# A change to a kernel

A Trainium2 kernel in raw Bass. Each change is traced through the code before it is run; then its result is given, and at the end why.

## The inputs

From the reference program:

~~~python
kernel_name = 'mk_early_fusion_d1_tok_img1024_r4_052d98'
~~~

The reference program's inputs, by name, type and shape:

~~~text
x: float32 [64, 3, 96, 96]
txt: float32 [64, 77, 256]
L0_tok_pixel_masks: float32 [4, 1, 168, 168]
L0_tok_conv_w: float32 [256, 3, 14, 14]
L0_tok_class_emb: float32 [256]
L0_tok_la_ln_q_g: float32 [256]
L0_tok_la_ln_q_b: float32 [256]
L0_tok_la_wq: float32 [256, 256]
L0_tok_la_ln_kv_g: float32 [256]
L0_tok_la_ln_kv_b: float32 [256]
L0_tok_la_wkv: float32 [256, 512]
L0_tok_la_proj_w: float32 [256, 256]
L0_tok_la_proj_b: float32 [256]
L0_tok_ga_ln_q_g: float32 [256]
L0_tok_ga_ln_q_b: float32 [256]
L0_tok_ga_wq: float32 [256, 256]
L0_tok_ga_ln_kv_g: float32 [256]
L0_tok_ga_ln_kv_b: float32 [256]
L0_tok_ga_wkv: float32 [256, 512]
L0_tok_ga_proj_w: float32 [256, 256]
L0_tok_ga_proj_b: float32 [256]
L0_tok_mod_w: float32 [256, 256]
L0_tok_mod_b: float32 [256]
L0_attn_ln_g: float32 [256]
L0_attn_ln_b: float32 [256]
L0_attn_w_qkv: float32 [256, 768]
L0_attn_b_qkv: float32 [768]
L0_attn_w_rel: float32 [16, 16]
L0_attn_w_out: float32 [256, 256]
L0_attn_b_out: float32 [256]
L0_ffn_expert_weights: float32 [2048, 2]
L0_ffn_expert_indices: int32 [2048, 2]
L0_ffn_w1_A: float32 [512, 256]
L0_ffn_w1_B: float32 [512, 1024]
L0_ffn_w2_A: float32 [512, 1024]
L0_ffn_w2_B: float32 [512, 256]
~~~

## The kernel

This version passes the check below. Parts that the changes do not touch are left out, as marked.

~~~python
from contextlib import ExitStack
import numpy as np
import concourse.bass as bass
from concourse import mybir
F32, I32 = mybir.dt.float32, mybir.dt.int32
ALU = mybir.AluOpType
ACT = mybir.ActivationFunctionType
X = mybir.AxisListType.X
NB, CIN, IMG = 64, 3, 96
C = 256
PS, CS, WIN = 14, 3, 2
NW = CS * CS
HW = WIN * WIN
TXT, T = 77, 82
H8, DH8 = 8, 32
NH, HD = 16, 16
HG, NT = 4, 4
GW = HG * T
NE, RANK, FF, TOPK = 8, 64, 1024, 2
NTOK = 2048
NTILE = 39
NSLOT = 48
EPS = 1e-5
PIX = CIN * PS * PS
PCH = 128
H_LOADS = ((0, 3), (3, 20), (20, 30), (30, 41))
class Semaphores:
    def __init__(self, nc, ctx):
        self.nc, self.ctx, self.made = nc, ctx, {}
    def __getitem__(self, name):
        if name not in self.made:
            self.made[name] = self.ctx.enter_context(self.nc.semaphore(name))
        return self.made[name]
def row(ap, parts):
    return ap.rearrange("(a n) -> a n", a=1).to_broadcast([parts, ap.shape[0]])
def tokenizer_block(nc, S, I, R, big, wqkv, cols, pout, cout, ident_all):
    NN = NTOK // 128 * TOPK
    HB = NB // 2
    GROUPS = ((0, 1), (1, 4), (4, 9), (9, 13), (13, 18))
# ... lines 40 to 57 left out
    with ExitStack() as ctx:
        def sb(name, shape, dt=F32):
            return ctx.enter_context(nc.sbuf_tensor(name, shape, dt))
        patches = big[0:PCH, 0:18 * 5 * 128].rearrange("p (n q t) -> p n q t", n=18, q=5)
        H = big[:, 0:NB * T // 128 * C].rearrange("p (n c) -> p n c", c=C)
# ... lines 63 to 83 left out
        PS8 = [ctx.enter_context(nc.psum_tensor(f"tk_ps{i}", [128, 512], F32)) for i in range(8)]
# ... lines 85 to 96 left out
        def gain(k, c):
            return cols[:, 4 * k + c:4 * k + c + 1]
        def shift(k):
            return cols[:, 4 * k + 2:4 * k + 4]
        def stat_of(item):
            kind, h, k = item
            return {"kv": 10 * h + 1 + k, "q": 10 * h, "lg": 20 + h, "gq": 22}[kind]
        block = ctx.enter_context(nc.Block())
        @block.sync
        def _(sp):
            sp.dma_start(ei[:].rearrange("p (n k) -> p n k", k=TOPK),
                         I["ff_expert_indices"].rearrange("(n p) k -> p n k", p=128)).then_inc(S["r_in"], 16)
            sp.dma_start(ew[:].rearrange("p (n k) -> p n k", k=TOPK),
                         I["ff_expert_weights"].rearrange("(n p) k -> p n k", p=128)).then_inc(S["r_in"], 16)
            sp.dma_start(steps[:], I["steps"]).then_inc(S["r_in"], 16)
# ... lines 112 to 148 left out
        def _(pool):
            pool.memset(mhalf[:], -0.5).then_inc(S["mhalf_set"], 1)
            pool.wait_ge(S["mhalf_set"], 1)
            def rstd(n):
                first, last = rs_order[n][0], rs_order[n][-1]
                a, b = stat_of(first), stat_of(last) + 1
                pool.wait_ge(S["mv_ready"], mv_count[last])
                pool.tensor_scalar(rs[:, a:b], mv[:, a:b, 1], EPS, 1.0, ALU.add, ALU.mult).then_inc(S["vareps"], 1)
                pool.wait_ge(S["vareps"], n + 1)
                pool.tensor_tensor(rs[:, a:b], rs[:, a:b], mhalf[:, 0:b - a], ALU.pow).then_inc(S["rs_ready"], 1)
            def add_patch(h, k):
                pool.wait_ge(S["pe_ready"], 9 * h + k + 1)
                if k > 1:
                    pool.wait_ge(S["red_sum"], 8 * h + k - 1)
                pool.tensor_tensor(red[:, h, :], pe[:, 0, :] if k == 1 else red[:, h, :], pe[:, k, :], ALU.add).then_inc(S["red_sum"], 1)
            def residual(h):
                pool.wait_ge(S["prw_in"], 16 * 7)
                pool.wait_ge(S["red_ready"], h + 1)
                pool.tensor_tensor(lout[:, h, :], red[:, h, :], pj_row[:], ALU.add).then_inc(S["res_row"], 1)
            def list_entries(lo, hi):
                for n in range(lo, hi):
                    pool.indirect_dma_start(out=slots, out_offset=bass.IndirectOffsetOnAxis(addri[:, n:n + 1], 0),
                                            in_=entry[:, n:n + 1], in_offset=None).then_inc(S["r_listed"], 16)
            rstd(0)
            for k in range(1, NW):
# ... lines 174 to 215 left out
            def shift_rows(k, w, cols_, dst):
                for c in range(2):
                    mm = te.matmul(dst, shiftb[:, k, c, :], w[:, c, cols_], start=(c == 0), stop=(c == 1))
                return mm
            def xnT(n):
                te.wait_ge(S["xn_ready"], n + 1)
                if n == 0:
                    te.wait_ge(S["ident_in"], 48)
                if n >= 2:
                    te.wait_ge(S["xT_ready"], n - 1)
                for c in range(2):
                    mm = te.transpose(PS8[2 + n % 2][:, c * 128:c * 128 + 128], xn[:, n % 2, c * 128:c * 128 + 128], ident_all[:])
                mm.then_inc(S["xT_ps"], 1)
# ... lines 229 to 255 left out
            def turn_agg(h):
                te.wait_ge(S["agg_ready"], h + 1)
                if h == 0:
                    te.wait_ge(S["shift_rows"], 4)
                else:
                    te.wait_ge(S["cout_ready"], 1)
                for c in range(2):
                    mm = te.transpose(PS8[4][:, c * 128:c * 128 + 128], agg[:, c * 128:c * 128 + 128], ident_all[:])
                mm.then_inc(S["tail_ps"], 1)
            def local_out(h):
                te.wait_ge(S["tail_act"], 4 * h + 1)
                te.wait_ge(S["prw_in"], 16 * 7)
                if h == 1:
                    te.wait_ge(S["tail_act"], 4)
                for c in range(2):
                    mm = te.matmul(PS8[5][:, 0:C], aggT[:, c, :], wpj[:, c, :], start=(c == 0), stop=(c == 1))
                mm.then_inc(S["tail_ps"], 1)
            def turn_lout(h):
                te.wait_ge(S["lout_ready"], h + 1)
                for c in range(2):
                    mm = te.transpose(PS8[4][:, c * 128:c * 128 + 128], lout[:, h, c * 128:c * 128 + 128], ident_all[:])
                mm.then_inc(S["tail_ps"], 1)
            def patch_out(h):
                te.wait_ge(S["tail_act"], 4 * h + 2)
                for c in range(2):
                    mm = te.matmul(PS8[5][:, 0:C], loutT[:, c, :], wmod[:, c, :], start=(c == 0), stop=(c == 1))
                mm.then_inc(S["tail_ps"], 1)
            def turn_weights(h):
                te.wait_ge(S["sg_ready"], h + 1)
                te.transpose(PS8[4][:, 0:H8], sg[:], ident_all[0:H8, 0:H8]).then_inc(S["tail_ps"], 1)
            def global_sum(h):
                te.wait_ge(S["prodg_ready"], h + 1)
                te.wait_ge(S["pout_ready"], h + 1)
                for c in range(2):
                    mm = te.matmul(PS8[5][:, c * HB:c * HB + HB], gv[:, c * 128:c * 128 + 128], sel[:], start=True, stop=True)
                mm.then_inc(S["tail_ps"], 1)
            def class_out(h):
                te.wait_ge(S["tail_act"], 4 * h + 4)
                for c in range(2):
                    mm = te.matmul(PS8[4][0:HB, 0:C], gaggT[:, c, :], gwpj[:, c, :], start=(c == 0), stop=(c == 1))
                mm.then_inc(S["tail_ps"], 1)
# ... lines 297 to 361 left out
            def copy_pe(n):
                act.wait_ge(S["conv_done"], n + 1)
                if n >= 9:
                    act.wait_ge(S["xn_ready"], place["kv", 0, n - 9] + 1)
                    act.wait_ge(S["red_sum"], 8)
                act.activation(pe[:, n % 9, :], PS8[n % 2][:, 0:C], ACT.Copy).then_inc(S["pe_ready"], 1)
            def copy_xT(n):
                act.wait_ge(S["xT_ps"], n + 1)
                if n >= 2:
                    act.wait_ge(S["proj_ps"], n - 1)
                act.activation(xT[:, n % 2, :, :], PS8[2 + n % 2][:, 0:256].rearrange("p (c t) -> p c t", c=2), ACT.Copy).then_inc(S["xT_ready"], 1)
            def copy_v(n):
                if items[n][0] != "kv":
                    return
                h, k = items[n][1:]
                act.wait_ge(S["proj_ps"], n + 1)
                if h == 1:
                    act.wait_ge(S["agg_ready"], 1)
                act.activation(kv[:, k, C:2 * C], PS8[n % 2][:, 0:C], ACT.Copy).then_inc(S["v_read"], 1)
            def exponent(h):
                act.wait_ge(S["sc_shifted"], h + 1)
                act.activation(sc[:], sc[:], ACT.Exp).then_inc(S["sc_exp"], 1)
            def copy_aggT(h):
                act.wait_ge(S["tail_ps"], 7 * h + 1)
                act.activation(aggT[:], PS8[4][:, 0:256].rearrange("p (c t) -> p c t", c=2), ACT.Copy).then_inc(S["tail_act"], 1)
            def copy_loutT(h):
                act.wait_ge(S["tail_ps"], 7 * h + 3)
                act.activation(loutT[:], PS8[4][:, 0:256].rearrange("p (c t) -> p c t", c=2), ACT.Copy).then_inc(S["tail_act"], 1)
            def global_exponent(h):
                act.wait_ge(S["sg_shifted"], h + 1)
                act.activation(sg[:], sg[:], ACT.Exp).then_inc(S["tail_act"], 1)
            def copy_gaggT(h):
                act.wait_ge(S["tail_ps"], 7 * h + 6)
                act.activation(gaggT[:], PS8[5][:, 0:2 * HB].rearrange("p (c b) -> p c b", c=2), ACT.Copy).then_inc(S["tail_act"], 1)
# ... lines 396 to 446 left out
        def _(v):
            def rchain(ins):
                rchain.n += 1
                ins.then_inc(S["r_step"], 1)
                v.wait_ge(S["r_step"], rchain.n)
# ... lines 452 to 459 left out
            for e in range(NE):
                ins = v.tensor_scalar(hit[:, e, :], ec[:], float(e), None, ALU.is_equal)
            ins.then_inc(S["r_hit"], 1)
            v.wait_ge(S["r_ps"], 1)
# ... lines 464 to 472 left out
            rchain(v.tensor_reduce(tef[:], past[:], X, ALU.add))
            rchain(v.tensor_scalar(tef[:], tef[:], float(NE - 1), None, ALU.min))
            rchain(v.tensor_copy(R["tile_expert"][:], tef[:]))
            rchain(v.tensor_tensor(base[:], tend[:], ntile[:], ALU.subtract))
            rchain(v.tensor_scalar(base[:], base[:], 128.0, None, ALU.mult))
            rchain(v.tensor_tensor(rank, upto, total, ALU.subtract))
            rchain(v.tensor_tensor(rank, rank, PS8[5][:, 0:NE * NN].rearrange("p (e n) -> p e n", e=NE), ALU.add))
# ... lines 480 to 483 left out
            rchain(v.tensor_copy(posi[:], pos[:]))
            v.tensor_scalar(ti[:], posi[:], 7, None, ALU.logical_shift_right)
            rchain(v.tensor_scalar(pi[:], posi[:], 127, None, ALU.bitwise_and))
            v.tensor_copy(tf[:], ti[:])
            rchain(v.tensor_copy(pf[:], pi[:]))
            rchain(v.scalar_tensor_tensor(out=addr[:], in0=pf[:], scalar=float(NSLOT), in1=tf[:], op0=ALU.mult, op1=ALU.add))
            v.tensor_copy(addri[:], addr[:]).then_inc(S["r_addr"], 1)
            def chain(ins):
                chain.n += 1
                ins.then_inc(S["tk_step"], 1)
                v.wait_ge(S["tk_step"], chain.n)
            chain.n = 0
            def statistics(item, src):
                k = stat_of(item)
                chain(v.bn_stats(stats[:, k, :], src))
                v.bn_aggr(mv[:, k, :], stats[:, k, :]).then_inc(S["mv_ready"], 1)
            def patch_stats(n):
                v.wait_ge(S["pe_ready"], n + 1)
                statistics(("kv", n // 9, n % 9), pe[:, n % 9, :])
            def mean_patch(h):
                v.wait_ge(S["red_sum"], 8 * h + 8)
                v.tensor_scalar(red[:, h, :], red[:, h, :], 1.0 / NW, None, ALU.mult).then_inc(S["red_ready"], 1)
                v.wait_ge(S["red_ready"], h + 1)
                statistics(("q", h, 0), red[:, h, :])
            def normalise(n):
                kind, h, k = items[n]
                src = {"kv": pe[:, k, :], "q": red[:, h, :], "gq": cls[:], "lg": lout[:, h, :]}[kind]
                m = stat_of(items[n])
                v.wait_ge(S["rs_ready"], rs_count[items[n]])
                if n >= 2:
                    v.wait_ge(S["xT_ps"], n - 1)
                v.tensor_scalar(xn[:, n % 2, :], src, mv[:, m, 0:1], rs[:, m:m + 1], ALU.subtract, ALU.mult).then_inc(S["xn_ready"], 1)
            def consume(n):
# ... lines 517 to 525 left out
                else:
                    if h == 1:
                        v.wait_ge(S["tail_ps"], 5)
                        v.wait_ge(S["tail_ps"], 6)
                    v.tensor_scalar(sg[:], bank[0:H8, C:C + 128], bs[:], None, ALU.add)
                    v.tensor_tensor(gv[:], bank[:, 0:C], gbv_row[:], ALU.add).then_inc(S["proj_read"], 1)
                v.wait_ge(S["proj_read"], n + 1)
            def dots(k):
                chain(v.tensor_tensor(kv[:, k, 0:C], kv[:, k, 0:C], qv[:], ALU.mult))
                chain(v.tensor_reduce(sc[:, k, :], kv[:, k, 0:C].rearrange("p (h d) -> p h d", h=H8), X, ALU.add))
            def softmax_shift():
                chain(v.tensor_scalar(sc[:], sc[:], float(C) ** -0.5, None, ALU.mult))
                chain(v.tensor_reduce(sx[:], sc[:].rearrange("p n h -> p h n"), X, ALU.max))
                v.tensor_tensor(sc[:], sc[:], sx[:].unsqueeze(1).to_broadcast([128, NW, H8]), ALU.subtract).then_inc(S["sc_shifted"], 1)
            def softmax_divide(h):
                v.wait_ge(S["sc_exp"], h + 1)
                chain(v.tensor_reduce(ssum[:], sc[:].rearrange("p n h -> p h n"), X, ALU.add))
                chain(v.reciprocal(rsum[:], ssum[:]))
                chain(v.tensor_tensor(sc[:], sc[:], rsum[:].unsqueeze(1).to_broadcast([128, NW, H8]), ALU.mult))
            def weigh(h):
                v.wait_ge(S["v_read"], NW * (h + 1))
                vals = kv[:, :, C:2 * C].rearrange("p n (h d) -> p n h d", h=H8)
                chain(v.tensor_tensor(vals, vals, sc[:].unsqueeze(3).to_broadcast([128, NW, H8, DH8]), ALU.mult))
            def window_sum(h):
                if h == 1:
                    v.wait_ge(S["tail_ps"], 1)
                vals = kv[:, :, C:2 * C]
                chain(v.tensor_tensor(vals[:, 0:4, :], vals[:, 0:4, :], vals[:, 4:8, :], ALU.add))
                chain(v.tensor_tensor(vals[:, 0:2, :], vals[:, 0:2, :], vals[:, 2:4, :], ALU.add))
                chain(v.tensor_tensor(vals[:, 0, :], vals[:, 0, :], vals[:, 1, :], ALU.add))
                chain(v.tensor_tensor(agg[:], vals[:, 0, :], vals[:, 8, :], ALU.add))
                v.tensor_tensor(agg[:], agg[:], bkv_row[:, C:2 * C], ALU.add).then_inc(S["agg_ready"], 1)
            def local_residual(h):
                v.wait_ge(S["tail_ps"], 7 * h + 2)
                v.wait_ge(S["res_row"], h + 1)
                v.tensor_tensor(lout[:, h, :], lout[:, h, :], PS8[5][:, 0:C], ALU.add).then_inc(S["lout_ready"], 1)
                v.wait_ge(S["lout_ready"], h + 1)
            def patch_row(h):
                v.wait_ge(S["tail_ps"], 7 * h + 4)
                v.tensor_tensor(pout[:, h, :], PS8[5][:, 0:C], mod_row[:], ALU.add).then_inc(S["pout_ready"], 1)
            def global_shift(h):
                s3 = sg[:].rearrange("p (w b) -> p w b", w=HW)
                chain(v.tensor_reduce(sgx[:], s3.rearrange("p w b -> p b w"), X, ALU.max))
                v.tensor_tensor(s3, s3, sgx[:].unsqueeze(1).to_broadcast([H8, HW, HB]), ALU.subtract).then_inc(S["sg_shifted"], 1)
            def global_divide(h):
                s3 = sg[:].rearrange("p (w b) -> p w b", w=HW)
                v.wait_ge(S["tail_act"], 4 * h + 3)
                chain(v.tensor_reduce(sgs[:], s3.rearrange("p w b -> p b w"), X, ALU.add))
                chain(v.reciprocal(sgr[:], sgs[:]))
                v.tensor_tensor(s3, s3, sgr[:].unsqueeze(1).to_broadcast([H8, HW, HB]), ALU.mult).then_inc(S["sg_ready"], 1)
            def global_weigh(h):
                v.wait_ge(S["tail_ps"], 7 * h + 5)
                g3 = gv[:].rearrange("p (h d) -> p h d", h=H8)
                v.tensor_tensor(g3, g3, PS8[4][:, 0:H8].unsqueeze(2).to_broadcast([128, H8, DH8]), ALU.mult).then_inc(S["prodg_ready"], 1)
            def class_row(h):
                v.wait_ge(S["tail_ps"], 7 * h + 7)
                v.tensor_tensor(cout[:, h, :], PS8[4][0:HB, 0:C], cls_row[:], ALU.add).then_inc(S["cout_ready"], 1)
# ... lines 583 to 631 left out
            normalise(12)
            chain(v.tensor_scalar(wgs0[:], wgs0[:], float(C) ** -0.5, None, ALU.mult))
            v.sem_inc(S["wgs_ready"], 1)
            for c in range(2):
                ins = v.tensor_scalar(wgs[:, c, :], wgs0[:, c, :], gain(3, c), None, ALU.mult)
            ins.then_inc(S["wgs_ready"], 1)
            mean_patch(1)
# ... lines 639 to 677 left out
            v.wait_ge(S["r_list_in"], 16)
            rchain(v.tensor_scalar(lst[:], R["slot_entry"][:], NTOK * TOPK - 1, None, ALU.min))
            rchain(v.tensor_scalar(R["slot_token"][:], lst[:], 1, None, ALU.logical_shift_right))
def attention_block(nc, S, I, A, W, H, ident_all, out):
    NTL = NB * T // 128
    NQ = NB // 4
    QT = 4 * T
    RH, RA, RV = 1024, 512, 3
# ... lines 686 to 688 left out
    def turned(b):
        return [n for n in range(NTL) if turn_at[n] == b]
    def projected(b):
        return [n for n in range(NTL) if last_of[n] == b - 3]
# ... lines 693 to 695 left out
    def valued(b):
        return [n for n in range(NTL) if first_of[n] == b + 1]
    def pieces(lo, size, ring):
        a = lo % ring
        first = min(size, ring - a)
        return [(a, 0, first)] + ([(0, first, size - first)] if first < size else [])
# ... lines 702 to 713 left out
    with ExitStack() as ctx:
        def sb(name, shape, dt=F32):
            return ctx.enter_context(nc.sbuf_tensor(name, shape, dt))
# ... lines 717 to 737 left out
        psS = ctx.enter_context(nc.psum_tensor("psS", [128, HG, 512], F32))
        psQ = ctx.enter_context(nc.psum_tensor("psQ", [128, 3, 512], F32))
        psO = ctx.enter_context(nc.psum_tensor("psO", [128, 512], F32))
        tokens = out.rearrange("b t c -> (b t) c")
        def bank(use):
            return psQ[:, place[use] % 3, :]
# ... lines 744 to 777 left out
            def prepare(n):
                pool.wait_ge(S["a_mv_ready"], n + 1)
                pool.tensor_scalar(rst[:, n % 4:n % 4 + 1], mv[:, n % 4, 1:2], 1.0 + EPS, EPS * EPS, ALU.mult, ALU.add).then_inc(S["a_var"], 1)
                pool.wait_ge(S["a_var"], n + 1)
                pool.tensor_tensor(rst[:, n % 4:n % 4 + 1], rst[:, n % 4:n % 4 + 1], mhalf[:], ALU.pow).then_inc(S["a_rst"], 1)
                pool.wait_ge(S["a_rst"], n + 1)
                if n >= 3:
                    pool.wait_ge(S["xT_done"], n - 2)
                pool.tensor_scalar(xh[:, n % 3, :], H[:, n, :], mv[:, n % 4, 0:1], rst[:, n % 4:n % 4 + 1],
                                   ALU.subtract, ALU.mult).then_inc(S["xh_ready"], 1)
            def add_row(n):
                pool.wait_ge(S["out_row_ready"], 1)
                pool.wait_ge(S["xh_ready"], n + 1)
                pool.tensor_tensor(H[:, n, :], H[:, n, :], out_row[:], ALU.add).then_inc(S["h_rowed"], 1)
            def add_project(n):
                pool.wait_ge(S["psQ_act"], by_act["project", n])
                pool.wait_ge(S["h_rowed"], n + 1)
                pool.tensor_tensor(H[:, n, :], H[:, n, :], po[:, n % 2, :], ALU.add).then_inc(S["res_ready"], 1)
# ... lines 796 to 814 left out
            def free(use):
                k = place[use]
                if k >= 3:
                    before = uses[k - 3]
                    if before[0] == "qk":
                        te.wait_ge(S["psQ_dve"], by_dve[before])
                    elif before[0] == "turn":
                        te.wait_ge(S["probT_ready"], before[1] + 1)
                    else:
                        te.wait_ge(S["psQ_act"], by_act[before])
            def xT(n):
                te.wait_ge(S["xh_ready"], n + 1)
                free(("xT", n))
                for c in range(2):
                    mm = te.transpose(bank(("xT", n))[:, 128 * c:128 * c + 128], xh[:, n % 3, 128 * c:128 * c + 128], ident_all[:])
                mm.then_inc(S["xT_done"], 1)
            def qk(q, j):
                te.wait_ge(S["psQ_act"], by_act["xT", tiles_of[q]])
                free(("qk", 4 * q + j))
                for a, lo, size in pieces(QT * q, QT, RH):
                    for c in range(2):
                        mm = te.matmul(bank(("qk", 4 * q + j))[:, lo:lo + size], wqkv[:, c, 128 * j:128 * j + 128], hT[:, c, a:a + size],
                                       start=(c == 0), stop=(c == 1))
                mm.then_inc(S["qk_done"], 1)
            def val(n):
                te.wait_ge(S["psQ_act"], by_act["xT", n])
                free(("val", n))
                a = 128 * n % RH
                for c in range(2):
                    mm = te.matmul(bank(("val", n))[:, 0:C], hT[:, c, a:a + 128], wv[:, c, :], start=(c == 0), stop=(c == 1))
                mm.then_inc(S["val_done"], 1)
            def scores(b):
                te.wait_ge(S["psQ_dve"], by_dve["qk", 4 * (b // 4) + 3])
                te.wait_ge(S["shifted"], 2 * b)
                par, cols = b // 4 % 2, slice(T * (b % 4), T * (b % 4) + T)
                for t in range(2):
                    for a in range(2):
                        s = (2 * t + a) * T
                        for g in range(HG):
                            rows = slice(32 * g, 32 * g + 32)
                            mm = te.matmul(psS[0:T, g, s:s + T], qT[rows, par, a, t, cols], kT[rows, par, a, t, cols],
                                           start=True, stop=True)
                mm.then_inc(S["scores_done"], 1)
            def turn(b, g):
                te.wait_ge(S["prob_ready"], 2 * b + g // 2 + 1)
                free(("turn", 4 * b + g))
                for s in range(4):
                    mm = te.transpose(bank(("turn", 4 * b + g))[0:T, s * T:s * T + T], prob[:, b % 2, g, s, :], ident_all[0:T, 0:T])
                mm.then_inc(S["turn_done"], 1)
            def weigh(b):
                te.wait_ge(S["probT_ready"], 4 * b + 4)
                te.wait_ge(S["v_in%d" % (b % 4)], 16 * v_pieces[b])
                if b == 0:
                    te.wait_ge(S["out_row_ready"], 1)
                te.wait_ge(S["attT_ready"], b)
                for h in range(NH):
                    k, s = h % 4, h // 4
                    mm = te.matmul(psO[32 * k:32 * k + 32, s * T:s * T + T], vv[:, b % 4, h, :],
                                   probT[:, b % 2, h % 8 // 2, 2 * (h // 8) + h % 2, :], start=True, stop=True, tile_position=(0, 32 * k))
                mm.then_inc(S["weigh_done"], 1)
            def turn_back(b):
                te.wait_ge(S["oT_ready"], b + 1)
                for s in range(4):
                    mm = te.transpose(psO[0:T, s * 128:s * 128 + 128], oT[:, s, :], ident_all[:])
                mm.then_inc(S["back_done"], 1)
            def turn_att(b):
                te.wait_ge(S["att_ready"], b + 1)
                for c in range(2):
                    mm = te.transpose(psO[:, c * T:c * T + T], att[:, 8 * c:8 * c + 8, :].rearrange("p h d -> p (h d)"), ident_all[0:T, 0:T])
                mm.then_inc(S["attT_ps"], 1)
            def project(n):
                te.wait_ge(S["attT_ready"], last_of[n] + 1)
                free(("project", n))
                a = 128 * n % RA
                for c in range(2):
                    mm = te.matmul(bank(("project", n))[:, 0:C], attT[:, c, a:a + 128], wout[:, c, :], start=(c == 0), stop=(c == 1))
                mm.then_inc(S["project_done"], 1)
# ... lines 892 to 926 left out
            def copy_xT(n):
                act.wait_ge(S["xT_done"], n + 1)
                gone, a = n - RH // 128, 128 * n % RH
                if gone >= 0:
                    act.wait_ge(S["val_done"], gone + 1)
                    act.wait_ge(S["qk_done"], 4 * ((128 * gone + 127) // QT + 1))
                act.activation(hT[:, :, a:a + 128], bank(("xT", n))[:, 0:256].rearrange("p (c t) -> p c t", c=2),
                               ACT.Copy).then_inc(S["psQ_act"], 1)
            def copy_val(n):
                act.wait_ge(S["val_done"], n + 1)
                if n >= RV:
                    for k in range(first_of[n - RV], last_of[n - RV] + 1):
                        act.wait_ge(S["v_in%d" % (k % 4)], 16 * v_pieces[k])
                act.activation(vs[:, n % RV, :, 0:HD], bank(("val", n))[:, 0:C].rearrange("p (h d) -> p h d", h=NH),
                               ACT.Copy).then_inc(S["psQ_act"], 1)
            def copy_oT(b):
                act.wait_ge(S["weigh_done"], b + 1)
                act.activation(oT[:].rearrange("p s t -> p (s t)"), psO[:, 0:4 * T], ACT.Copy).then_inc(S["oT_ready"], 1)
            def copy_attT(b):
                act.wait_ge(S["attT_ps"], b + 1)
                done = (T * b + T - RA + 127) // 128
                if done > 0:
                    act.wait_ge(S["project_done"], done)
                for a, lo, size in pieces(T * b, T, RA):
                    ins = act.activation(attT[:, :, a:a + size], psO[:, 0:2 * T].rearrange("p (c t) -> p c t", c=2)[:, :, lo:lo + size], ACT.Copy)
                ins.then_inc(S["attT_ready"], 1)
            def copy_project(n):
                act.wait_ge(S["project_done"], n + 1)
                if n >= 2:
                    act.wait_ge(S["res_ready"], n - 1)
                act.activation(po[:, n % 2, :], bank(("project", n))[:, 0:C], ACT.Copy).then_inc(S["psQ_act"], 1)
            def exponent(b, half):
                act.wait_ge(S["shifted"], 2 * b + half + 1)
                act.activation(prob[:, b % 2, 2 * half:2 * half + 2, :, :], prob[:, b % 2, 2 * half:2 * half + 2, :, :],
                               ACT.Exp).then_inc(S["prob_ready"], 1)
            def copy_probT(b, g):
                act.wait_ge(S["turn_done"], 4 * b + g + 1)
                if g == 0 and b >= 2:
                    act.wait_ge(S["weigh_done"], b - 1)
                act.activation(probT[:, b % 2, g, :, :].rearrange("p s t -> p (s t)"), bank(("turn", 4 * b + g))[0:T, 0:4 * T],
                               ACT.Copy).then_inc(S["probT_ready"], 1)
            for n in range(3):
                copy_xT(n)
            act.wait_ge(S["vv_ones"], 1)
            copy_val(0)
            for n in range(3, 6):
                copy_xT(n)
            for b in range(NB + 3):
                if 0 <= b - 2 < NB:
                    copy_oT(b - 2)
                if 0 <= b - 1 < NB:
                    copy_probT(b - 1, 0)
                for n in turned(b):
                    copy_xT(n)
                for n in valued(b):
                    copy_val(n)
                if 0 <= b - 1 < NB:
                    copy_probT(b - 1, 1)
                if b < NB:
                    exponent(b, 0)
                for n in projected(b):
                    copy_project(n)
                if 0 <= b - 1 < NB:
                    copy_probT(b - 1, 2)
                if b < NB:
                    exponent(b, 1)
                if 0 <= b - 1 < NB:
                    copy_probT(b - 1, 3)
                if 0 <= b - 2 < NB:
                    copy_attT(b - 2)
        @block.vector
        def _(v):
            def normal_stats(n):
                if n >= 4:
                    v.wait_ge(S["xh_ready"], n - 3)
                v.wait_ge(S["h_in%d" % sum(n >= lo for lo, _ in H_LOADS[1:])], 16)
                v.bn_stats(stats[:, n % 2, :], H[:, n, :]).then_inc(S["a_st"], 1)
                v.wait_ge(S["a_st"], n + 1)
                v.bn_aggr(mv[:, n % 4, :], stats[:, n % 2, :]).then_inc(S["a_mv_ready"], 1)
            def read_qk(q, j):
                v.wait_ge(S["qk_done"], 4 * q + j + 1)
                if q >= 2:
                    v.wait_ge(S["scores_done"], 4 * (q - 1))
                dst, scal, add, t = (qT, ownq, qadd, j) if j < 2 else (kT, own, kadd, j - 2)
                for a in range(2):
                    ins = v.scalar_tensor_tensor(out=dst[:, q % 2, a, t, :].rearrange("p (b t) -> p b t", b=4),
                                                 in0=bank(("qk", 4 * q + j))[:, 0:QT].rearrange("p (b t) -> p b t", b=4),
                                                 scalar=scal[:, a:a + 1], in1=add[:, a, t, :].unsqueeze(1).to_broadcast([128, 4, T]),
                                                 op0=ALU.mult, op1=ALU.add)
                ins.then_inc(S["psQ_dve"], 1)
            def shift(b, half):
                v.wait_ge(S["scores_done"], b + 1)
                if b >= 2:
                    v.wait_ge(S["turn_done"], 4 * (b - 1))
                s4 = psS[0:T, 2 * half:2 * half + 2, 0:4 * T].rearrange("p g (s t) -> p g s t", s=4)
                v.tensor_reduce(mx[:, half, :, :], s4, X, ALU.max).then_inc(S["max_ready"], 1)
                v.wait_ge(S["max_ready"], 2 * b + half + 1)
                v.tensor_tensor(prob[:, b % 2, 2 * half:2 * half + 2, :, :], s4,
                                mx[:, half, :, :].unsqueeze(3).to_broadcast([T, 2, 4, T]), ALU.subtract).then_inc(S["shifted"], 1)
            def normalise(b):
                v.wait_ge(S["back_done"], b + 1)
                v.wait_ge(S["attT_ps"], b)
                o3 = psO[0:T, :].rearrange("p (h e) -> p h e", h=NH)
                v.reciprocal(rden[:], o3[:, :, HD:HD + 1]).then_inc(S["rden_ready"], 1)
                v.wait_ge(S["rden_ready"], b + 1)
                v.tensor_tensor(att[:], o3[:, :, 0:HD], rden[:].to_broadcast([T, NH, HD]), ALU.mult).then_inc(S["att_ready"], 1)
            v.tensor_copy(bvb[:], bqkv[:, 4:6].unsqueeze(2).to_broadcast([128, 2, 128])).then_inc(S["bvb_ready"], 1)
            for n in range(3):
                normal_stats(n)
            v.wait_ge(S["a_w_in"], 16 * 7)
            v.tensor_scalar(ownq[:], own[:], float(HD) ** -0.5, None, ALU.mult).then_inc(S["a_step"], 1)
            v.wait_ge(S["a_step"], 1)
            for a in range(2):
                v.tensor_scalar(bown[:, a, 0:2], bqkv[:, 0:2], ownq[:, a:a + 1], None, ALU.mult)
                ins = v.tensor_scalar(bown[:, a, 2:4], bqkv[:, 2:4], own[:, a:a + 1], None, ALU.mult)
            ins.then_inc(S["a_step"], 1)
            v.wait_ge(S["a_step"], 2)
            for a in range(2):
                for t in range(2):
                    v.tensor_scalar(qadd[:, a, t, :], qrel[:, a, :], bown[:, a, t:t + 1], None, ALU.add)
                    ins = v.tensor_scalar(kadd[:, a, t, :], kt0[:, a, :], wrel[:, a, t, 0:1], bown[:, a, 2 + t:3 + t], ALU.mult, ALU.add)
            ins.then_inc(S["a_step"], 1)
            v.wait_ge(S["a_step"], 3)
            for a in range(2):
                for t in range(2):
                    ins = v.scalar_tensor_tensor(out=kadd[:, a, t, :], in0=kt1[:, a, :], scalar=wrel[:, a, t, 1:2], in1=kadd[:, a, t, :],
                                                 op0=ALU.mult, op1=ALU.add)
            ins.then_inc(S["a_step"], 1)
            v.wait_ge(S["a_step"], 4)
            v.wait_ge(S["out_row_ps"], 1)
            v.tensor_tensor(out_row[:], out_row[:], psO[:, 0:C], ALU.add).then_inc(S["out_row_ready"], 1)
            for j in range(4):
                read_qk(0, j)
            early = [n for n in range(NTL) if turn_at[n] - 2 < 0]
            for n in early[3:]:
                normal_stats(n)
            read_qk(1, 0)
            for b in range(NB + 3):
                if b < NB:
                    shift(b, 0)
                    shift(b, 1)
                if 0 <= b - 2 < NB:
                    normalise(b - 2)
                for n in turned(b + 2):
                    if n not in early:
                        normal_stats(n)
                if (b + 1) // 4 + 1 < NQ:
                    read_qk((b + 1) // 4 + 1, (b + 1) % 4)
def expert_block(nc, S, I, R, W, H, ident_all, out):
    NTL, NF, U = NTOK // 128, FF // 128, 4
    with ExitStack() as ctx:
        def sb(name, shape, dt=F32):
            return ctx.enter_context(nc.sbuf_tensor(name, shape, dt))
        w1aT, w1b, w2aT = W["w1aT"], W["w1b"], W["w2aT"]
        w2b = sb("w2b", [128, NE, C])
        w2bs = sb("w2bs", [128, 4, C])
        w1as = sb("w1as", [128, 3, 2, 2 * RANK]); w1bs = sb("w1bs", [128, 2, FF // 2]); w2as = sb("w2as", [128, 2, NF, RANK])
        xin = sb("xin", [128, 16, C]); xn = sb("f_xn", [128, 2, C]); xT = sb("f_xT", [128, 2, 2, 128])
        stats = sb("f_stats", [128, 4, 6]); mv = sb("f_mv", [128, 8, 2]); rs = sb("f_rs", [128, 8]); mhalf = sb("f_mhalf", [128, 4])
        t1T = sb("t1T", [128, 2, 128]); hT = sb("f_hT", [128, 2, NF, 128])
        t2 = sb("t2", [128, 2, 128]); yv = sb("yv", [128, 4, C])
        xg = H[:, 0:NTL, :]
        NHI = (NB * T // 128 - NTL) // TOPK
        yg_lo = H[:, NTL:NTL + TOPK * NHI, :].rearrange("p (n k) c -> p n k c", k=TOPK)
        yg_hi = sb("yg_hi", [128, NTL - NHI, TOPK, C])
        def yg(n, k):
            return yg_lo[:, n, k, :] if n < NHI else yg_hi[:, n - NHI, k, :]
        def yg_two(n):
            return yg_lo[:, n:n + 2, :, :] if n < NHI else yg_hi[:, n - NHI:n - NHI + 2, :, :]
        psX = ctx.enter_context(nc.psum_tensor("psX", [128, 512], F32))
        psT1 = ctx.enter_context(nc.psum_tensor("psT1", [128, 512], F32))
        psH = ctx.enter_context(nc.psum_tensor("psH", [128, 2, 2, 512], F32))
        psT2 = ctx.enter_context(nc.psum_tensor("psT2", [128, 512], F32))
        psY = ctx.enter_context(nc.psum_tensor("psY", [128, 512], F32))
        tokens = out.rearrange("b t c -> (b t) c")
        texp = R["tile_expert"]
        block = ctx.enter_context(nc.Block())
        @block.sync
        def _(sp):
            for half in range(2):
                sp.dma_start(w2b[RANK * half:RANK * half + RANK, :, :],
                             I["ff_w2_B"].rearrange("(e r) c -> r e c", r=RANK)).then_inc(S["w2b_in"], 16)
            for u in range(U):
                sp.wait_ge(S["y_sent%d" % u], 16 * len(range(u, NTILE, U)))
            rows = R["rows"][0:NTOK * TOPK, :].rearrange("(n p k) c -> p n k c", p=128, k=TOPK)
            for n in range(0, NTL, 2):
                sp.dma_start(yg_two(n), rows[:, n:n + 2, :, :]).then_inc(S["yg_in%d" % (n // 2)], 16)
            for n in range(0, NTL, 2):
                sp.wait_ge(S["res_even"], n // 2 + 1)
                sp.wait_ge(S["res_odd"], n // 2 + 1)
                sp.dma_start(tokens[n * 128:(n + 2) * 128, :].rearrange("(n p) c -> p n c", p=128), xg[:, n:n + 2, :]).then_inc(S["res_out"], 16)
            sp.wait_ge(S["res_out"], 16 * NTL // 2)
        @block.gpsimd
        def _(pool):
            pool.memset(mhalf[:], -0.5).then_inc(S["f_consts"], 1)
            def gather(j):
                if j >= 16:
                    pool.wait_ge(S["f_xn_ready"], j - 15)
                pool.indirect_dma_start(out=xin[:, j % 16, :], out_offset=None, in_=tokens[0:NTOK, :],
                                        in_offset=bass.IndirectOffsetOnAxis(R["slot_token"][:, j:j + 1], 0)
                                        ).then_inc(S["xin%d" % (j // 4 % 4)], 16)
            def rstd(j):
                a, b = j % 8, j % 8 + min(4, NTILE - j)
                pool.wait_ge(S["f_vareps"], j // 4 + 1)
                if j == 0:
                    pool.wait_ge(S["f_consts"], 1)
                pool.tensor_tensor(rs[:, a:b], rs[:, a:b], mhalf[:, 0:b - a], ALU.pow).then_inc(S["f_rs_ready"], 1)
            def scatter(j):
                pool.wait_ge(S["y_ready"], j + 1)
                pool.indirect_dma_start(out=R["rows"], out_offset=bass.IndirectOffsetOnAxis(R["slot_entry"][:, j:j + 1], 0),
                                        in_=yv[:, j % 4, :], in_offset=None).then_inc(S["y_sent%d" % (j % 4)], 16)
            for j in range(4):
                gather(j)
            rstd(0)
            for j in range(4, 8):
                gather(j)
            rstd(4)
            for j in range(8, 12):
                gather(j)
            for j in range(NTILE):
                if j + 12 < NTILE:
                    gather(j + 12)
                if j % 4 == 0 and j + 8 < NTILE:
                    rstd(j + 8)
                if j >= 2:
                    scatter(j - 2)
            scatter(NTILE - 2)
            scatter(NTILE - 1)
            for n in range(1, NTL, 2):
                pool.wait_ge(S["first_added"], n + 1)
                pool.wait_ge(S["second_weighed"], n + 1)
                pool.tensor_tensor(xg[:, n, :], xg[:, n, :], yg(n, 1), ALU.add).then_inc(S["res_odd"], 1)
        @block.tensor
        def _(te):
            def A(j):
                te.wait_ge(S["f_xn_ready"], j + 1)
                if j >= 1:
                    te.wait_ge(S["f_xT_ready"], j)
                for c in range(2):
                    mm = te.transpose(psX[:, c * 128:c * 128 + 128], xn[:, j % 2, c * 128:c * 128 + 128], ident_all[:])
                mm.then_inc(S["f_xT_ps"], 1)
            def B(j):
                te.wait_ge(S["f_xT_ready"], j + 1)
                te.wait_ge(S["w1as_ready"], j + 1)
                if j >= 1:
                    te.wait_ge(S["t1_ready"], j)
                for c in range(2):
                    mm = te.matmul(psT1[:, 0:128], w1as[:, j % 3, c, :], xT[:, j % 2, c, :], start=(c == 0), stop=(c == 1))
                mm.then_inc(S["t1_ps"], 1)
            def hidden(j):
                te.wait_ge(S["t1_ready"], j + 1)
                te.wait_ge(S["w1bs_ready"], j + 1)
                if j >= 2:
                    te.wait_ge(S["gelu_ready"], j - 1)
                for f in range(NF // 2):
                    for half in range(2):
                        rows = slice(RANK * half, RANK * half + RANK)
                        mm = te.matmul(psH[:, j % 2, half, f * 128:f * 128 + 128], w1bs[rows, j % 2, f * 128:f * 128 + 128],
                                       t1T[rows, j % 2, :], start=True, stop=True)
                mm.then_inc(S["h_ps"], 1)
            def D(j):
                te.wait_ge(S["gelu_ready"], j + 1)
                te.wait_ge(S["w2as_ready"], j + 1)
                if j >= 1:
                    te.wait_ge(S["t2_ready"], j)
                for f in range(NF // 2):
                    for half in range(2):
                        mm = te.matmul(psT2[RANK * half:RANK * half + RANK, 0:128], w2as[:, j % 2, f + 4 * half, :], hT[:, j % 2, f + 4 * half, :],
                                       start=(f == 0), stop=(f == NF // 2 - 1))
                mm.then_inc(S["t2_ps"], 1)
            def Y(j):
                te.wait_ge(S["t2_ready"], j + 1)
                te.wait_ge(S["w2bs_ready"], j + 1)
                if j >= 1:
                    te.wait_ge(S["y_ready"], j)
                te.matmul(psY[:, 0:C], t2[:, j % 2, :], w2bs[:, j % 2, :],
                          start=True, stop=True).then_inc(S["y_ps"], 1)
            A(0)
            B(0)
            A(1)
            B(1)
            A(2)
            hidden(0)
            B(2)
            A(3)
            for j in range(NTILE):
                if j + 1 < NTILE:
                    hidden(j + 1)
                D(j)
                if j + 3 < NTILE:
                    B(j + 3)
                if j >= 1:
                    Y(j - 1)
                if j + 4 < NTILE:
                    A(j + 4)
            Y(NTILE - 1)
        @block.scalar
        def _(act):
            def copy_xT(j):
                act.wait_ge(S["f_xT_ps"], j + 1)
                if j >= 2:
                    act.wait_ge(S["t1_ps"], j - 1)
                act.activation(xT[:, j % 2, :, :], psX[:, 0:256].rearrange("p (c t) -> p c t", c=2), ACT.Copy).then_inc(S["f_xT_ready"], 1)
            def copy_t1(j):
                act.wait_ge(S["t1_ps"], j + 1)
                if j >= 2:
                    act.wait_ge(S["h_ps"], j - 1)
                act.activation(t1T[:, j % 2, :], psT1[:, 0:128], ACT.Copy).then_inc(S["t1_ready"], 1)
            def gelu(j):
                act.wait_ge(S["h_ps"], j + 1)
                if j >= 2:
                    act.wait_ge(S["t2_ps"], j - 1)
                act.activation(hT[:, j % 2, :, :], psH[:, j % 2, :, :].rearrange("p h (f t) -> p (h f) t", f=4),
                               ACT.Gelu).then_inc(S["gelu_ready"], 1)
            def copy_y(j):
                act.wait_ge(S["y_ps"], j + 1)
                if j >= 4:
                    act.wait_ge(S["y_sent%d" % (j % 4)], 16 * (j // 4))
                act.activation(yv[:, j % 4, :], psY[:, 0:C], ACT.Copy).then_inc(S["y_ready"], 1)
            copy_xT(0)
            copy_t1(0)
            copy_xT(1)
            copy_t1(1)
            copy_xT(2)
            gelu(0)
            copy_t1(2)
            copy_xT(3)
            for j in range(NTILE):
                if j + 1 < NTILE:
                    gelu(j + 1)
                if j + 3 < NTILE:
                    copy_t1(j + 3)
                if j >= 1:
                    copy_y(j - 1)
                if j + 4 < NTILE:
                    copy_xT(j + 4)
            copy_y(NTILE - 1)
            for n in range(NTL):
                if n % 2 == 0:
                    act.wait_ge(S["yg_in%d" % (n // 2)], 16)
                act.activation(yg(n, 1), yg(n, 1), ACT.Copy,
                               scale=R["weight"][:, 2 * n + 1:2 * n + 2]).then_inc(S["second_weighed"], 1)
        @block.vector
        def _(v):
            def statistics(j):
                n = min(4, NTILE - j)
                v.wait_ge(S["xin%d" % (j // 4 % 4)], 64 * (j // 16) + 16 * n)
                for k in range(j, j + n):
                    v.bn_stats(stats[:, k % 4, :], xin[:, k % 16, :]).then_inc(S["f_st"], 1)
                v.wait_ge(S["f_st"], j + n)
                for k in range(j, j + n):
                    v.bn_aggr(mv[:, k % 8, :], stats[:, k % 4, :]).then_inc(S["f_mv_ready"], 1)
                v.wait_ge(S["f_mv_ready"], j + n)
                v.tensor_scalar(rs[:, j % 8:j % 8 + n], mv[:, j % 8:j % 8 + n, 1], EPS, None, ALU.add).then_inc(S["f_vareps"], 1)
            def normalise(j):
                v.wait_ge(S["f_rs_ready"], j // 4 + 1)
                if j >= 2:
                    v.wait_ge(S["f_xT_ps"], j - 1)
                v.tensor_scalar(xn[:, j % 2, :], xin[:, j % 16, :], mv[:, j % 8, 0:1], rs[:, j % 8:j % 8 + 1],
                                ALU.subtract, ALU.mult).then_inc(S["f_xn_ready"], 1)
            def expert(j):
                return v.value_load(texp[0:1, j:j + 1], min_val=0, max_val=NE - 1)
            def own_w1a(j, e):
                if j >= 3:
                    v.wait_ge(S["t1_ps"], j - 2)
                v.tensor_copy(w1as[:, j % 3, :, :], w1aT[:, bass.ds(e, 1), :, :, :].rearrange("p a c d r -> p (a c) (d r)")).then_inc(S["w1as_ready"], 1)
            def own_w1b(j, e):
                if j >= 2:
                    v.wait_ge(S["h_ps"], j - 1)
                v.tensor_copy(w1bs[:, j % 2, :], w1b[:, bass.ds(e, 1), :].rearrange("p a c -> p (a c)")).then_inc(S["w1bs_ready"], 1)
            def own_w2a(j, e):
                if j >= 2:
                    v.wait_ge(S["t2_ps"], j - 1)
                v.tensor_copy(w2as[:, j % 2, :, :], w2aT[:, bass.ds(e, 1), :, :].rearrange("p a c r -> p (a c) r")).then_inc(S["w2as_ready"], 1)
            def own_w2b(j, e):
                if j >= 2:
                    v.wait_ge(S["y_ps"], j - 1)
                v.tensor_copy(w2bs[:, j % 2, :], w2b[:, bass.ds(e, 1), :].rearrange("p a c -> p (a c)")).then_inc(S["w2bs_ready"], 1)
            def copy_t2(j):
                v.wait_ge(S["t2_ps"], j + 1)
                if j >= 2:
                    v.wait_ge(S["y_ps"], j - 1)
                v.tensor_copy(t2[:, j % 2, :], psT2[:, 0:128]).then_inc(S["t2_ready"], 1)
            held = {}
            statistics(0)
            normalise(0)
            normalise(1)
            v.wait_ge(S["w2b_in"], 32)
            for j in range(4):
                held[j] = expert(j)
                if j < 3:
                    own_w1a(j, held[j])
                if j < 2:
                    own_w1b(j, held[j])
                if j < 1:
                    own_w2a(j, held[j])
            normalise(2)
            statistics(4)
            normalise(3)
            own_w1a(3, held[3])
            normalise(4)
            for j in range(NTILE):
                if j + 4 < NTILE:
                    held[j + 4] = expert(j + 4)
                if j + 1 < NTILE:
                    own_w2a(j + 1, held[j + 1])
                if j + 2 < NTILE:
                    own_w1b(j + 2, held[j + 2])
                if j + 4 < NTILE:
                    own_w1a(j + 4, held[j + 4])
                own_w2b(j, held[j])
# ... lines 1338 to 1352 left out
def shape_constants():
    half = HD // 2
    pos = np.arange(T, dtype=np.float64)[None, :]
    freq = np.exp(np.arange(0, HD, 2, dtype=np.float64) * (-np.log(10000.0) / HD))[:, None]
    sin, cos = np.sin(pos * freq), np.cos(pos * freq)
    qrel, kt0, kt1 = (np.zeros((128, 2, T), np.float32) for _ in range(3))
    own = np.zeros((128, 2), np.float32)
    for a in range(2):
        for g in range(HG):
# ... lines 1362 to 1365 left out
            kt0[lo + half:lo + HD, a], kt1[lo + half:lo + HD, a] = -sin, cos
    nn = NTOK // 128 * TOPK
    n, k = np.arange(nn) // TOPK, np.arange(nn) % TOPK
    entry = ((n * 128 + np.arange(128)[:, None]) * TOPK + k).astype(np.int32)
    unfilled = (NTOK * TOPK + np.arange(NSLOT) * 128 + np.arange(128)[:, None]).astype(np.int32)
    steps = np.concatenate([np.arange(NSLOT), 128 * np.arange(nn)]).astype(np.float32)
    keep = np.ones((NE, nn), np.float32)
    keep[:, 0] = 0
    return {"entry": entry, "unfilled": unfilled, "steps": np.tile(steps, (128, 1)), "keep": np.tile(keep, (128, 1, 1)),
            "upper": np.triu(np.ones((128, 128), np.float32), 1), "ident": np.eye(128, dtype=np.float32),
            "sel": np.tile(np.eye(NB // 2, dtype=np.float32), (HW, 1)), "qrel": qrel, "kt0": kt0, "kt1": kt1,
            "own": own}
def patch_rows(x):
    s = CS * PS
    a = np.asarray(x)[:, :, :WIN * s, :WIN * s].reshape(2, NB // 2, CIN, WIN, CS, PS, WIN, CS, PS)
    a = a.transpose(2, 5, 8, 0, 4, 7, 3, 6, 1).reshape(PIX, 2 * NW, 128)
    a = np.concatenate([a, np.zeros((5 * PCH - PIX, 2 * NW, 128), a.dtype)])
    return a.reshape(5, PCH, 2 * NW, 128).transpose(1, 2, 0, 3)
def conv_rows(w):
    a = np.asarray(w).reshape(C, PIX).T
    a = np.concatenate([a, np.zeros((5 * PCH - PIX, C), a.dtype)])
    return a.reshape(5, PCH, C).transpose(1, 0, 2)
def columns(inputs):
    names = ["L0_tok_%s_ln_%s_%s" % (s, w, p) for s in ("la", "ga") for w in ("q", "kv") for p in "gb"]
    return np.concatenate([np.asarray(inputs[n]).reshape(-1, 128).T for n in names + ["L0_attn_ln_g", "L0_attn_ln_b", "L0_attn_b_qkv"]], axis=1)
def relative_rows(w_rel):
    half = HD // 2
    laid = np.zeros((128, 2, 2, 2), np.float32)
    for a in range(2):
        for g in range(HG):
            for k in range(2):
                lo = 32 * g + HD * (1 - a) + half * k
                for t in range(2):
                    for par in range(2):
                        laid[lo:lo + half, a, t, par] = w_rel[par::2, 8 * t + 2 * g + a]
    return laid
def build(nc, I, out):
    with ExitStack() as ctx:
        S = Semaphores(nc, ctx)
        ident_all = ctx.enter_context(nc.sbuf_tensor("ident_all", [128, 128], F32))
        R = {"list": nc.dram_tensor("slot_list", (128, NSLOT), I32, kind="Internal").ap(),
             "rows": nc.dram_tensor("entry_rows", (NTOK * TOPK + NSLOT * 128, C), F32, kind="Internal").ap(),
             "fused": nc.dram_tensor("fused_rows", (NB * T, C), F32, kind="Internal").ap(),
             "weight": ctx.enter_context(nc.sbuf_tensor("entry_weight", [128, NTOK // 128 * TOPK], F32)),
             "tile_expert": ctx.enter_context(nc.sbuf_tensor("tile_expert", [128, NSLOT], I32)),
             "slot_entry": ctx.enter_context(nc.sbuf_tensor("slot_entry", [128, NSLOT], I32)),
             "slot_token": ctx.enter_context(nc.sbuf_tensor("slot_token", [128, NSLOT], I32))}
        with ExitStack() as front:
            cols = front.enter_context(nc.sbuf_tensor("cols", [128, 26], F32))
            wqkv = front.enter_context(nc.sbuf_tensor("wqkv", [128, 2, 3 * C], F32))
            big = front.enter_context(nc.sbuf_tensor("big", [128, 18 * 5 * 128], F32))
            H = big[:, 0:NB * T // 128 * C].rearrange("p (n c) -> p n c", c=C)
            pout = front.enter_context(nc.sbuf_tensor("pout", [128, 2, C], F32))
            cout = front.enter_context(nc.sbuf_tensor("cout", [NB // 2, 2, C], F32))
            tokenizer_block(nc, S, I, R, big, wqkv, cols, pout, cout, ident_all)
            W = {name: front.enter_context(nc.sbuf_tensor("ex_" + name, shape, F32))
# ... lines 1422 to 1425 left out
def kernel(**inputs):
# ... lines 1427 to 1430 left out
    def give(name, a):
        a = np.ascontiguousarray(a)
        arrays["in_" + name] = a
        I[name] = nc.dram_tensor("in_" + name, a.shape, mybir.dt.from_np(a.dtype), kind="ExternalInput").ap()
# ... lines 1435 to 1448 left out
    out = nc.dram_tensor("out", (NB, T, C), F32, kind="ExternalOutput").ap()
# ... lines 1450 to 1453 left out
~~~

## The check

Each version is built for the chip and then run in the instruction-level simulator with its race detector on. The run must end, and the outputs must be finite and agree with the reference within bounds. A version can fail by a data race, a semaphore race, a deadlock, NaN or inf, wrong values, a read of memory that it has not written, or a refusal by the build. The simulator fills memory that was never written with NaN and refuses most reads of bytes that still belong to an earlier tile.

## Change 1, to the kernel above

~~~diff
--- before.py
+++ after.py
@@ -1134,7 +1134,7 @@
             def scatter(j):
                 pool.wait_ge(S["y_ready"], j + 1)
                 pool.indirect_dma_start(out=R["rows"], out_offset=bass.IndirectOffsetOnAxis(R["slot_entry"][:, j:j + 1], 0),
-                                        in_=yv[:, j % 4, :], in_offset=None).then_inc(S["y_sent%d" % (j % 4)], 16)
+                                        in_=yv[:, j % 4, :], in_offset=None, bounds_check=NTOK * TOPK - 1, oob_is_err=False).then_inc(S["y_sent%d" % (j % 4)], 16)
             for j in range(4):
                 gather(j)
             rstd(0)
~~~

### Trace

1. The diff has one hunk, in `scatter(j)` of `expert_block`, on the Pool queue. The indirect DMA from `yv[:, j % 4, :]` into `R["rows"]`, indexed by `R["slot_entry"][:, j:j + 1]`, gains `bounds_check=NTOK * TOPK - 1` and `oob_is_err=False`. The increment stays `S["y_sent%d" % (j % 4)]`, 16. No shape, buffer or wait changes.

2. Limit value. NTOK * TOPK = 2048 * 2 = 4096, so the limit is 4095. Does it cut off a real entry? The constant `entry = ((n * 128 + np.arange(128)[:, None]) * TOPK + k)`, with n up to 15, partition up to 127 and k up to 1, peaks at 2047 * 2 + 1 = 4095. With the limit as the largest allowed index, which the `- 1` spells, entry 4095 still lands. The minimum is 0. No real entry exceeds the limit.

3. Which indices are now skipped? `unfilled = (NTOK * TOPK + np.arange(NSLOT) * 128 + np.arange(128)[:, None])` runs from 4096 to 4096 + 47 * 128 + 127 = 10239. All of these lie above 4095, so every padding lane is out of bounds and, with `oob_is_err=False`, is dropped rather than reported. `rows` has 4096 + 48 * 128 = 10240 rows, so before the change those lanes wrote rows 4096 and up.

4. Does anyone read rows 4096 and up? In the sync block, `rows = R["rows"][0:NTOK * TOPK, :]` is the printed read, sent by `yg_two(n)` loads for n = 0, 2, ..., 14. It covers rows 0 to 4095 only. The tail of `rows` was a dump area. Leaving it unwritten exposes no NaN to these loads.

5. Are all of rows 0 to 4095 still written? Each real entry is put in one slot by `list_entries`, which writes `entry[:, n:n + 1]` at `addri`. The slot count used is bounded by 32 full tiles plus one partial tile for each expert after the first: at most 32 + 7 = 39 = NTILE, matching the loop. Tiles j = 0 to 38 are all scattered: j - 2 inside the loop gives 0 to 36, then `scatter(NTILE - 2)` and `scatter(NTILE - 1)` give 37 and 38. The same real rows are written as before.

6. Units of the limit. Could it be compared with an element or byte offset, dropping real rows? `IndirectOffsetOnAxis(..., 0)` names axis 0, whose unit is one row of C = 256 floats, and the indices in `slot_entry` are row numbers. A check on the index along that axis takes 4095 as a row. The Trainium skill does not say how the limit is encoded; the printed line is consistent with rows.

7. Semaphore count under dropped lanes. A tile with 128 real entries moves 128 rows; one with 5 moves 5; a wholly padded late tile, such as j = 38 when routing is even, moves none. Would `y_sent` stall short of 16? The Trainium skill, on why a DMA increments by 16, states that on SWDGE all 16 engines post the +1 whatever the transfer shape; completion is its own descriptor, separate from the data pairs. The increment is attached to the instruction, so a skipped lane costs data and no count.

8. Counts by hand. Slot 0 takes j = 0, 4, ..., 36: 10 scatters, 160. Slot 3 takes j = 3, ..., 35: 9 scatters, 144. Sync waits `16 * len(range(u, NTILE, U))` = 160, 160, 160, 144. `copy_y(j)` at j = 4 waits 16 on `y_sent0`, at j = 20 waits 80, at j = 38 waits 16 * 9 = 144 on `y_sent2`. Each scatter on one slot is preceded by `y_ready` >= j + 1, which follows that wait, so one DMA per semaphore is in flight.

9. Ordering. Reuse of `yv[:, j % 4, :]` is held by the same `y_sent` wait; reading fewer lanes adds no access. The DRAM read of `rows` follows all four waits. Real indices are unique within and across scatters, so the duplicate-index warning in the skill's DMA rules is not met.

10. Operand legality. The DMA is indirect and issued from GpSimd, where the skill places indirect DMAs. Neighbours on Pool, the gather and `rstd`, use their own semaphores; gathers index `slot_token`, clamped by `NTOK * TOPK - 1` before the shift, and are untouched.

11. Weighing. No fault was found. The riskiest new behaviour is the dropped padding lanes; it is closed by the `[0:NTOK * TOPK, :]` read slice, with the completion increment independent of lanes moved. The remaining doubt is how the builder handles the two keywords. The forecast is a pass.

Verdict before the run: it passes the check (chance of passing: 91 in 100).

### Result

The version passed the check.

## Why change 1 passed

A near version produced NaN or inf:

~~~text
NonfiniteError: entry_rows has 131072 nan elements, 100%
~~~

From that version to this one:

~~~diff
--- before.py
+++ after.py
@@ -1135,5 +1135,5 @@
                 pool.wait_ge(S["y_ready"], j + 1)
                 pool.indirect_dma_start(out=R["rows"], out_offset=bass.IndirectOffsetOnAxis(R["slot_entry"][:, j:j + 1], 0),
-                                        in_=yv[:, j % 4, :], in_offset=None, bounds_check=NTOK * TOPK - 1, oob_is_err=False, compute_op=ALU.add).then_inc(S["y_sent%d" % (j % 4)], 16)
+                                        in_=yv[:, j % 4, :], in_offset=None, bounds_check=NTOK * TOPK - 1, oob_is_err=False).then_inc(S["y_sent%d" % (j % 4)], 16)
             for j in range(4):
                 gather(j)
~~~

The easiest way for this to break was the content of `entry_rows`. Padding lanes carry entries from `unfilled`, 4096 to 10239. The limit `NTOK * TOPK - 1` = 4095 drops them, so rows from 4096 up stay unwritten by `scatter`.

What keeps this right is `rows = R["rows"][0:NTOK * TOPK, :]`, which reads only rows 0 to 4095. Real entries peak at 2047 * 2 + 1 = 4095, so each is still written, and by a plain store.

The near version differs only by `compute_op=ALU.add`. An accumulating DMA reads its destination first (a skill page's rule). `R["rows"]` is an Internal tensor that no printed line fills before `scatter`. The simulator starts unwritten memory as NaN, and NaN plus `yv` is NaN.

The message's 131072 equals 128 * 2 * 2 * 256, the size of one `yg_two(n)` load, so the NaN was likely reported at such a read, with every element bad. Without `compute_op` the old bytes never enter the result.

The trace in hindsight. The forecast was right. Steps 2 to 4 decided it: 4095 as the highest real entry, 4096 as the lowest padding entry, and a read slice that ends at row 4095. The count in step 7, by which dropped lanes cost no increment, supports it.



Step 5 leans on left-out lines, since the setting of `slots` and the ranges passed to `list_entries` are not printed. Step 2 took the limit to include 4095, and step 6 took it to count rows. The pass settles in the simulator that the limit drops no real row, and also that the waits on `y_sent` are still met. How a chip counts dropped lanes is not run.

To carry over. When an indirect scatter gains a bounds check, compare the limit with the highest real index and the lowest padding index, then confirm that later reads stop below the dropped rows. If it also accumulates, look for the line that first fills the destination.
